# A change to a kernel

A Trainium2 kernel in raw Bass. Each change is traced through the code before it is run; then its result is given, and at the end why.

## The inputs

From the reference program:

~~~python
kernel_name = 'mk_cond_seq_d2_seqx_r4_797be2'
~~~

The reference program's inputs, by name, type and shape:

~~~text
x: float32 [8, 256, 256]
cond_256: float32 [8, 64]
fside_BxS_0: float32 [8, 256]
L0_cond_Wd: float32 [128, 256]
L0_cond_bd: float32 [128]
L0_cond_Wu: float32 [256, 128]
L0_cond_bu: float32 [256]
L0_cond_Wdd: float32 [32768, 64]
L0_cond_bdd: float32 [32768]
L0_cond_Wdu: float32 [32768, 64]
L0_cond_bdu: float32 [32768]
L1_cond_W_t1: float32 [256, 64]
L1_cond_b_t1: float32 [256]
L1_cond_W_t2: float32 [256, 256]
L1_cond_b_t2: float32 [256]
L1_cond_W_c: float32 [1536, 256]
L1_cond_b_c: float32 [1536]
L1_cond_W_qkv: float32 [768, 256]
L1_cond_b_qkv: float32 [768]
L1_cond_W_o: float32 [256, 256]
L1_cond_b_o: float32 [256]
L1_cond_W_f1: float32 [1024, 256]
L1_cond_b_f1: float32 [1024]
L1_cond_W_f2: float32 [256, 1024]
L1_cond_b_f2: float32 [256]
~~~

## The kernel

This version passes the check below. Parts that the changes do not touch are left out, as marked.

~~~python
import concourse.bass as bass
from concourse import mybir
from contextlib import ExitStack
FP32 = mybir.dt.float32
F32R = mybir.dt.float32r
ALU = mybir.AluOpType
ACT = mybir.ActivationFunctionType
AX = mybir.AxisListType
B = 8
P = 256
D = 256
BN = 128
HC = 64
NH, DH = 16, 16
F = 1024
KT = D // 128
# ... lines 17 to 20 left out
G, HALF, PP = 2, 2, 4
SET = G * HALF
STK = 3 * DH
# ... lines 24 to 31 left out
C_BC = C_EMB + KT * B
# ... lines 33 to 35 left out
T_G1, T_QB, T_KB, T_VB, T_G2, T_F1 = 0, 2, 4, 6, 8, 10
NPAR = 18
NPAR_A = 6
# ... lines 39 to 42 left out
B_Q, B_K, B_V = 1, 2, 0
M0, M1 = 3, 4
VAL = 5
X, Y = 6, 7
F1_BANKS = (Y, X, Y, X)
def build(nc, x_tok, x_feat, cols_in, hbd_in, ident_in, base_in, small_w, wc_in, wqkv_in, wf1_in, wdelta_in,
          wf2_in, wo_in, rows_in, bcrow_in, out):
    ctx = ExitStack()
    with ctx:
        def sb(name, shape, dt=FP32):
            return ctx.enter_context(nc.sbuf_tensor(name, shape, dt))
        def sem(name):
            return ctx.enter_context(nc.semaphore(name))
        wqkv = [sb(f"wqkv_{p}", [128, KT, 3 * D], F32R) for p in ("hi", "lo")]
        wo = [sb(f"wo_{p}", [128, KT, D], F32R) for p in ("hi", "lo")]
        wf1 = [sb(f"wf1_{p}", [128, KT, F], F32R) for p in ("hi", "lo")]
        wf2 = [sb(f"wf2_{p}", [128, FT, D], F32R) for p in ("hi", "lo")]
        k_stack = [sb(f"k_stack{i}", [128, PP, G, P], F32R) for i in range(2)]
        q_stack = [sb(f"q_stack{i}", [128, HALF, PP, G, P], F32R) for i in range(2)]
# ... lines 62 to 67 stand in the diff
        qk_parts = g_hi[:, :, :].rearrange("p (w h g) n -> p w h g n", w=2, h=2)
        arena = sb("arena", [128, 6656])
        wc = arena[:, 0:3072].rearrange("p (k n) -> p k n", k=KT)
        wqkv_f = arena[:, 3072:4608].rearrange("p (k n) -> p k n", k=KT)
        wt1 = arena[0:HC, 4608:4864]
        wt2 = arena[:, 4864:5376].rearrange("p (k n) -> p k n", k=KT)
        cond_t = arena[0:HC, 5376:5376 + B]
        wf1_f = ring[:, NCHUNK % RING, :].rearrange("p (k n) -> p k n", k=KT)
        def tile(at):
            return arena[:, at:at + 512].rearrange("p (t n) -> p t n", t=2)
        x_in = [tile(0), tile(512)]
        a2y = tile(1024)
        xT = tile(1536)
        h1 = tile(2048)
        h2 = tile(2560)
        o_tok = tile(3072)
        a12 = [tile(3584), tile(4096)]
        v_aug = [arena[:, 4608 + i * 1024:5632 + i * 1024].rearrange("p (t h n) -> p t h n", t=TT, h=NH)
                 for i in range(2)]
        o_aug = sb("o_aug", [128, SET, P])
# ... lines 88 to 91 left out
        wd_cur = base[:, 768:1024].rearrange("p (k n) -> p k n", k=KT)
        a1bo = base[:, 0:256]
        a2bf2 = base[:, 256:512]
        h1T = [sb(f"h1T_{p}", [128, KT, P], F32R) for p in ("hi", "lo")]
        h2T = [sb(f"h2T_{p}", [128, KT, P], F32R) for p in ("hi", "lo")]
        oT = [sb(f"oT_{p}", [128, KT, P], F32R) for p in ("hi", "lo")]
# ... lines 98 to 102 left out
        par_a = sb("par_a", [128, NPAR_A])
        par_t = [sb(f"par_t{i}", [128, NPAR - NPAR_A]) for i in range(2)]
        s1 = sb("s1", [128, KT, B])
        z2 = sb("z2", [128, KT, B])
        s2 = sb("s2", [128, KT, B])
        mod = sb("mod", [128, 8, B])
        negmax = sb("negmax", [128, TT, NH])
        negmaxT = sb("negmaxT", [NH, P], F32R)
# ... lines 111 to 116 left out
        mv2 = sb("mv2", [128, TT, 2])
        ve1 = sb("ve1", [128, TT])
        ve2 = sb("ve2", [128, TT])
# ... lines 120 to 125 stand in the diff
        qk_scr = nc.dram_tensor("qk_scr", (2, 128, 3, G * P), FP32).ap()
        a_scr = nc.dram_tensor("a_scr", (B, 2 * D), FP32).ap()
# ... lines 128 to 134 stand in the diff
        (pe_cond, act_cond, dve_cond, w_hi, w_lo, init_done, pool_init, ones_set) = map(sem, (
            "pe_cond", "act_cond", "dve_cond", "w_hi", "w_lo", "init_done", "pool_init",
            "ones_set"))
        (xb_ready, wd_ready, pa_ready, pt_ready, down_done, relu_ready, up_done, x1_ready, st1_ready, rs1_ready,
         h1_ready, h1tr_done, h1T_hi, h1T_lo, q_done, q_hi, q_lo, k_done, k_hi, k_lo, v_done, v_ready) = map(sem, (
            "xb_ready", "wd_ready", "pa_ready", "pt_ready", "down_done", "relu_ready", "up_done", "x1_ready",
            "st1_ready", "rs1_ready", "h1_ready", "h1tr_done", "h1T_hi", "h1T_lo", "q_done", "q_hi", "q_lo",
            "k_done", "k_hi", "k_lo", "v_done", "v_ready"))
        (q_saved, k_saved, q_stacked, k_stacked, sm_done, sm_read, mtr_done, negmaxT_ready, m_stacked, st_done,
         exp_done, pv_done, o_copied, otr_done, rden_ready, o_ready, ontr_done, oT_hi, oT_lo, wo_done) = map(sem, (
# ... lines 145 to 147 left out
        (abias_ready, x2base_ready, a1o_ready, x2_ready, st2_ready, rs2_ready, h2_ready, x2b_ready, h2tr_done, h2T_hi,
         h2T_lo, f1_done, gelu_done, g_hi_done, g_lo_done, f2_done, a2y_ready, x3_ready, ve1_ready, ve2_ready,
         bns1_ready, bns2_ready) = map(sem, (
            "abias_ready", "x2base_ready", "a1o_ready", "x2_ready", "st2_ready", "rs2_ready", "h2_ready", "x2b_ready",
            "h2tr_done", "h2T_hi", "h2T_lo", "f1_done", "gelu_done", "g_hi_done", "g_lo_done", "f2_done",
            "a2y_ready", "x3_ready", "ve1_ready", "ve2_ready",
            "bns1_ready", "bns2_ready"))
        def nth(b, n, k):
            return b * n + k
        def real(b):
            return not isinstance(b, int) or 0 <= b < B
        def later(b, n=1):
            return not isinstance(b, int) or b >= n
# ... lines 161 to 164 left out
        def _(sp):
            def load_chunk(n):
# ... lines 167 to 170 left out
                sp.dma_start(ring[:, n % RING, 0:src.shape[1]], src).then_inc(ld_ring[n % RING], 16)
            def load_front(b, par_):
                if later(b):
                    sp.wait_ge(down_done, nth(b, 1, 0))
                sp.dma_start(xT, x_feat[bass.ds(b, 1)].rearrange("o (k p) n -> p (o k) n", p=128)).then_inc(ld_xT, 16)
                if later(b, 2):
                    sp.wait_ge(x1_saved, nth(b - 1, 16, 0))
# ... lines 178 to 180 left out
            def save_x1(b, par_):
                sp.wait_ge(x1_ready, nth(b, 1, 1))
                sp.dma_start(x1_scr[bass.ds(b, 1)].rearrange("o (t p) n -> p (o t) n", p=128), x_in[par_])\
                  .then_inc(x1_saved, 16)
            def store(b, par_):
                sp.wait_ge(x3_ready, nth(b, 1, 1))
                sp.dma_start(out[bass.ds(b, 1)].rearrange("o (t p) n -> p (o t) n", p=128), x2[par_])\
                  .then_inc(stored, 16)
            def load_residual(b, par_):
                if later(b, 2):
                    sp.wait_ge(stored, nth(b - 1, 16, 0))
                if not real(b + 2):
                    sp.wait_ge(x1_saved, nth(b, 16, 16))
                sp.dma_start(x2[par_], x1_scr[bass.ds(b, 1)].rearrange("o (t p) n -> p (o t) n", p=128))\
                  .then_inc(ld_x2, 16)
                sp.dma_start(a12[par_].rearrange("p t n -> p (t n)"),
                             a_scr[bass.ds(b, 1), :].to_broadcast([128, 2 * D])).then_inc(ld_a12, 16)
            def save_qk(b, w, hi, lo, saved, stacked):
# ... lines 199 to 201 left out
                sp.wait_ge(hi, nth(b, 1, 1))
                sp.dma_start(qk_scr[w, :, first:second + 1:second - first],
                             qk_parts[:, w, 0].rearrange("p g n -> p (g n)").unsqueeze(1)
                             .to_broadcast([128, 2, G * P]).bitcast(FP32)).then_inc(saved, 16)
                sp.wait_ge(lo, nth(b, 1, 1))
                sp.dma_start(qk_scr[w, :, last], qk_parts[:, w, 1].rearrange("p g n -> p (g n)").bitcast(FP32))\
                  .then_inc(saved, 16)
            def stack(b, w, dst, saved, done):
                sp.wait_ge(saved, nth(b, 32, 32))
                for half in range(HALF):
                    at = half * STK
                    to = dst[at:at + STK, half] if w == 0 else dst[at:at + STK]
                    for part in range(3):
                        sp.dma_start(to[part * DH:(part + 1) * DH].rearrange("d j g n -> d j (g n)").bitcast(FP32),
                                     qk_scr[w, half * 64:half * 64 + 64, part].rearrange("(j d) n -> d j n", d=DH))\
                          .then_inc(done, 16)
            def phase1(i, par_):
                if real(i + 2):
                    load_front(i + 2, par_)
                if real(i + 1):
                    save_qk(i + 1, 0, q_hi, q_lo, q_saved, q_stacked)
                if real(i):
                    sp.wait_ge(negmaxT_ready, nth(i, 1, 1))
                    sp.dma_start(q_stack[par_][MROW:MROW + 1].rearrange("o a j g n -> o (a j g) n").bitcast(FP32),
                                 negmaxT[:, :].bitcast(FP32)).then_inc(m_stacked, 16)
                if real(i + 1):
                    save_qk(i + 1, 1, k_hi, k_lo, k_saved, k_stacked)
                    stack(i + 1, 0, q_stack[1 - par_], q_saved, q_stacked)
                    stack(i + 1, 1, k_stack[1 - par_], k_saved, k_stacked)
            def phase2(i, par_):
                if real(i - 2):
                    store(i - 2, par_)
                if real(i):
                    load_residual(i, par_)
                if real(i + 2):
                    save_x1(i + 2, par_)
# ... lines 238 to 250 left out
            sp.dma_start(rows[:, :, :], rows_in).then_inc(ld_rows, 16)
# ... lines 252 to 260 left out
            sp.wait_ge(dve_cond, 3)
            sp.dma_start(a_scr, a_sb[:, :]).then_inc(a_saved, 16)
            save_x1(0, 0)
# ... lines 264 to 270 stand in the diff
            save_qk(1, 0, q_hi, q_lo, q_saved, q_stacked)
            save_qk(1, 1, k_hi, k_lo, k_saved, k_stacked)
            stack(1, 0, q_stack[1], q_saved, q_stacked)
# ... lines 274 to 279 left out
            phase2(0, 0)
            phase1(1, 1)
            phase2(1, 1)
            with sp.Fori(2, B - 3, 2) as j:
                for u in range(2):
                    phase1(j + u, u)
                    phase2(j + u, u)
            for i in range(B - 2, B + 2):
                phase1(i, i % 2)
                phase2(i, i % 2)
            sp.wait_ge(stored, 16 * B)
        @block.gpsimd
        def _(pool):
            def rstd(b, st_ready, mv, ve, ve_ready, rs, rs_ready):
                pool.wait_ge(st_ready, nth(b, 1, 1))
                pool.tensor_tensor(ve[:, :], mv[:, :, 1], eps[:, :], ALU.add).then_inc(ve_ready, 1)
                pool.wait_ge(ve_ready, nth(b, 1, 1))
                pool.tensor_tensor(rs[:, :], ve[:, :], neghalf[:, :], ALU.pow).then_inc(rs_ready, 1)
            def biased(b, par_):
                pool.wait_ge(ld_x, nth(b, 16, 16))
                pool.tensor_tensor(x_in[par_], x_in[par_], one(rows[:, 0, :]), ALU.add).then_inc(xb_ready, 1)
            def rstd_front(b):
                rstd(b, st1_ready, mv1, ve1, ve1_ready, rs1, rs1_ready)
            def residual(b, par_):
                if later(b):
                    pool.wait_ge(x2b_ready, nth(b, 1, 0))
                pool.wait_ge(ld_a12, nth(b, 16, 16))
                pool.tensor_tensor(a1bo, a12[par_][:, 0, :], rows[:, 1, :], ALU.mult).then_inc(abias_ready, 1)
                pool.tensor_tensor(a2bf2, a12[par_][:, 1, :], rows[:, 2, :], ALU.mult).then_inc(abias_ready, 1)
                pool.wait_ge(ld_x2, nth(b, 16, 16))
                pool.wait_ge(abias_ready, nth(b, 2, 1))
                pool.tensor_tensor(x2[par_], x2[par_], one(a1bo), ALU.add).then_inc(x2base_ready, 1)
            def residual_end(b, par_):
                rstd(b, st2_ready, mv2, ve2, ve2_ready, rs2, rs2_ready)
# ... lines 314 to 345 stand in the diff
                act.wait_ge(down_done, nth(b, 1, 1))
                if isinstance(b, int) and b == 1:
                    act.wait_ge(up_done, 1)
                act.activation(downT, PS[:, at, 0:P], ACT.Relu, bias=cols[:, C_BD:C_BD + 1]).then_inc(relu_ready, 1)
            def tiles(out, at, func, column=None, scale=False):
                for f in range(KT):
                    kw = {} if column is None else {"scale" if scale else "bias": column(f)}
                    last = act.activation(out[:, f, :], PS[:, at, f * P:(f + 1) * P], func, **kw)
                return last
# ... lines 355 to 365 stand in the diff
                    act.wait_ge(q_saved, nth(b, 32, 0))
                tiles(qk_parts[:, 0, 0], B_Q, ACT.Identity, lambda f: par_a[:, T_QB + f:T_QB + f + 1]).then_inc(q_hi, 1)
            def k_high(b):
                act.wait_ge(k_done, nth(b, 1, 1))
                if later(b):
                    act.wait_ge(k_saved, nth(b, 32, 0))
                tiles(qk_parts[:, 1, 0], B_K, ACT.Identity, lambda f: par_a[:, T_KB + f:T_KB + f + 1]).then_inc(k_hi, 1)
            def copy_v(b, par_):
                act.wait_ge(v_done, nth(b, 1, 1))
                for t in range(TT):
                    last = act.activation(v_aug[par_][:, t, :, 0:DH],
                                          PS[:, B_V, t * D:(t + 1) * D].rearrange("p (h n) -> p h n", n=DH), ACT.Copy)
                last.then_inc(v_ready, 1)
            def copy_negmax(i):
                act.wait_ge(mtr_done, nth(i, 1, 1))
                if later(i):
                    act.wait_ge(m_stacked, nth(i, 16, 0))
                act.activation(negmaxT[:, :], PS[0:NH, X, 0:P], ACT.Copy).then_inc(negmaxT_ready, 1)
            def copy_o(i, pair_):
# ... lines 385 to 390 stand in the diff
                    q_high(b)
                if real(a):
                    copy_o(a, 1)
                if real(i):
                    copy_negmax(i)
# ... lines 396 to 401 stand in the diff
                    tiles(oT[0], M0, ACT.Identity, lambda f: par_t[1 - par_][:, f:f + 1]).then_inc(oT_hi, 1)
                if real(c):
                    for m in range(4):
                        act.wait_ge(f1_done, nth(c, 4, m + 1))
                        for f in range(2):
                            col = T_F1 - NPAR_A + 2 * m + f
# ... lines 408 to 413 stand in the diff
                    if real(a):
                        h2T_high(a, 1 - par_)
                    return
                if real(c):
                    act.wait_ge(g_lo_done, nth(c, 4, 4))
                for n in range(ST_STEPS):
                    s, j = n // SET_STEPS, n % SET_STEPS
                    act.wait_ge(st_done, nth(i, ST_STEPS, n + 1))
                    if s >= 2 and j == 0:
                        act.wait_ge(pv_done, nth(i, SET, s - 1))
                    act.activation(probs[s % 2][:, j].rearrange("p t q -> p (t q)"), bank(n % S_BANKS), ACT.Exp,
                                   scale=DH ** -0.5).then_inc(exp_done, 1)
                    if n == 0 and real(i + 2):
                        relu(i + 2, X)
                    if n == 3 and real(a):
                        h2T_high(a, 1 - par_)
                    if n == 11:
                        copy_o(i, 0)
                    if n == 12 and real(i + 2):
                        h1T_high(i + 2, X)
            def copy_delta(n):
# ... lines 435 to 437 left out
                act.activation(dtmp[:, n % 2, :], bank(n % 2), ACT.Copy).then_inc(delta_copied, 1)
            def weights_high(n, w):
                act.wait_ge(ld_ring[n % RING], 16 * (n // RING + 1))
                size = w[0].shape[1] * w[0].shape[2]
                act.activation(w[0][:, :, :].rearrange("p k n -> p (k n)"), ring[:, n % RING, 0:size], ACT.Copy)\
# ... lines 443 to 445 left out
            for f in range(KT):
                last = act.activation(s1[:, f, :], PS[:, M1, f * B:(f + 1) * B], ACT.Silu,
# ... lines 448 to 454 left out
            act.activation(wqkv[0][:, :, :], wqkv_f, ACT.Copy).then_inc(w_hi, 1)
            for n in range(2, NCHUNK // 2):
                copy_delta(n)
                if n == 5:
                    relu(0, X)
            relu(1, Y)
            h1T_high(0, X)
# ... lines 462 to 464 left out
            h1T_high(1, Y)
            weights_high(NCHUNK, wf1)
            q_high(1)
            k_high(1)
            copy_v(1, 1)
# ... lines 470 to 475 stand in the diff
            phase2(1, 1)
            with act.Fori(2, B - 3, 2) as j:
                for u in range(2):
                    phase1(j + u, u)
                    phase2(j + u, u)
            for i in range(B - 2, B + 2):
                phase1(i, i % 2)
                phase2(i, i % 2)
        @block.vector
        def _(dve):
            def cut(lo, x, hi):
                return dve.tensor_tensor(lo, x, hi.bitcast(FP32), ALU.subtract)
            def stats(b, x, ready, bn, bn_ready, mv, st_ready):
                dve.wait_ge(ready, nth(b, 1, 1))
# ... lines 490 to 497 left out
            def normalise(b, h, x, mv, rs, rs_ready, h_ready):
                dve.wait_ge(rs_ready, nth(b, 1, 1))
                for t in range(TT):
                    last = dve.tensor_scalar(h[:, t, :], x[:, t, :], mv[:, t, 0:1], rs[:, t:t + 1],
                                             ALU.subtract, ALU.mult)
                last.then_inc(h_ready, 1)
            def low_part(b, hi_ready, lo_ready, lo, hi, at, column, op):
                dve.wait_ge(hi_ready, nth(b, 1, 1))
                for f in range(KT):
                    last = dve.scalar_tensor_tensor(lo[:, f, :], PS[:, at, f * P:(f + 1) * P], column(f),
                                                    hi[:, f, :].bitcast(FP32), op, ALU.subtract)
                last.then_inc(lo_ready, 1)
            def adapter_down(b):
                if later(b):
                    dve.wait_ge(down_done, nth(b, 1, 0))
                dve.tensor_copy(wd_cur, w_ad[:, bass.ds(b, 1), 0:D].rearrange("p o (k n) -> p (o k) n", k=KT))\
                   .then_inc(wd_ready, 1)
            def parameters_a(b):
                if later(b):
                    dve.wait_ge(k_hi, nth(b, 1, 0))
                    dve.wait_ge(k_lo, nth(b, 1, 0))
                dve.tensor_copy(par_a[:, :], par[:, bass.ds(b, 1), 0:NPAR_A].rearrange("p o n -> p (o n)"))\
                   .then_inc(pa_ready, 1)
            def x1_stats(b, par_, at):
                dve.wait_ge(up_done, nth(b, 1, 1))
                dve.wait_ge(xb_ready, nth(b, 1, 1))
                dve.tensor_tensor(x_in[par_], bank(at).rearrange("p (t n) -> p t n", t=TT), x_in[par_], ALU.add)\
                   .then_inc(x1_ready, 1)
                stats(b, x_in[par_], x1_ready, bn1, bns1_ready, mv1, st1_ready)
            def norm1(b, par_):
# ... lines 528 to 538 stand in the diff
            def k_low(b):
                low_part(b, k_hi, k_lo, qk_parts[:, 1, 1], qk_parts[:, 1, 0], B_K,
                         lambda f: par_a[:, T_KB + f:T_KB + f + 1], ALU.add)
            def o_divided(a, par_):
                dve.wait_ge(otr_done, nth(a, 1, 1))
                o4 = PS[:, M0:M0 + 2, :].rearrange("p t (h n) -> p t h n", n=32)
                dve.reciprocal(rden[:, :, :], o4[:, :, :, DH]).then_inc(rden_ready, 1)
                dve.wait_ge(rden_ready, nth(a, 1, 1))
                for t in range(TT):
                    last = dve.tensor_tensor(o_tok[:, t, :].rearrange("p (h n) -> p h n", n=DH), o4[:, t, :, 0:DH],
                                             rden[:, t, :].unsqueeze(2).to_broadcast([128, NH, DH]), ALU.mult)
                last.then_inc(o_ready, 1)
            def residual(a, par_):
                dve.wait_ge(wo_done, nth(a, 1, 1))
                dve.wait_ge(x2base_ready, nth(a, 1, 1))
                dve.tensor_tensor(h2, bank(M1).rearrange("p (t n) -> p t n", t=TT), one(a12[par_][:, 0, :]), ALU.mult)\
                   .then_inc(a1o_ready, 1)
                dve.wait_ge(a1o_ready, nth(a, 1, 1))
                dve.tensor_tensor(x2[par_], x2[par_], h2, ALU.add).then_inc(x2_ready, 1)
            def gelu_cut(c, m):
                dve.wait_ge(gelu_done, nth(c, 4, m + 1))
                two = slice(2 * m, 2 * m + 2)
                dve.tensor_copy(g_hi[:, two, :], gelu_f[:, two, :]).then_inc(g_hi_done, 1)
                dve.wait_ge(g_hi_done, nth(c, 4, m + 1))
# ... lines 563 to 573 stand in the diff
                    q_low(b)
                if real(a):
                    if later(a, 2):
# ... lines 577 to 586 stand in the diff
                        dve.wait_ge(q_saved, nth(b, 32, 32))
                    gelu_cut(c, 0)
                if real(a):
                    residual(a, 1 - par_)
                if real(c):
                    gelu_cut(c, 1)
                if real(a):
                    stats(a, x2[1 - par_], x2_ready, bn2, bns2_ready, mv2, st2_ready)
                if real(c):
                    if real(b):
                        dve.wait_ge(k_saved, nth(b, 32, 32))
                    gelu_cut(c, 2)
                if real(a):
                    normalise(a, h2, x2[1 - par_], mv2, rs2, rs2_ready, h2_ready)
                if real(c):
                    gelu_cut(c, 3)
                if real(i + 2):
                    adapter_down(i + 2)
                    parameters_a(i + 2)
            def row_max(b, n):
                s, t, j = n // 4, n // 2 % 2, 2 * (n % 2)
                g, half = s // HALF, s % HALF
                at = half * PP * G + j * G + g
                dve.wait_ge(sm_done, nth(b, SM_STEPS, n + 1))
                dve.tensor_reduce(negmax[:, t, at:at + G + 1:G], bank(M0 + n % 2).rearrange("p (j n) -> p j n", j=2),
                                  AX.X, ALU.max, negate=True).then_inc(sm_read, 1)
            def phase2(i, par_):
                a, c = i - 1, i - 2
                if real(c):
                    mlp_end(c, par_)
                for n in range(SM_STEPS):
                    if real(i + 1):
# ... lines 619 to 630 stand in the diff
            dve.wait_ge(pe_cond, 2)
            for f in range(KT):
                last = dve.scalar_tensor_tensor(z2[:, f, :], PS[:, VAL, f * B:(f + 1) * B], cols[:, C_BT2 + f:C_BT2 + f + 1],
                                                cols[:, C_EMB + f * B:C_EMB + (f + 1) * B], ALU.add, ALU.add)
            last.then_inc(dve_cond, 1)
            def add_delta(n):
                w = n // 4
                if n == 0:
                    dve.scalar_tensor_tensor(base[:, 0:512], base[:, 512:1024], DELTA_SCALE, base[:, 0:512],
                                             ALU.mult, ALU.add).then_inc(init_done, 1)
# ... lines 641 to 643 left out
                dve.scalar_tensor_tensor(w_ad[:, :, c0:c0 + 64].rearrange("p b c -> p c b"),
                                         bank(2 + n % 2).rearrange("p (c b) -> p c b", b=B), DELTA_SCALE,
                                         base[:, c0:c0 + 64].unsqueeze(2).to_broadcast([128, 64, B]),
                                         ALU.mult, ALU.add).then_inc(delta_ready, 1)
            def weights_low(n, w):
                size = w[0].shape[1] * w[0].shape[2]
                dve.wait_ge(w_hi, 2 + n - NCHUNK)
                cut(w[1][:, :, :].rearrange("p k n -> p (k n)"), ring[:, n % RING, 0:size],
# ... lines 652 to 654 left out
            dve.tensor_tensor(mod[:, :, :], PS[:, M1, 0:8 * B].rearrange("p (c b) -> p c b", b=B),
                              cols[:, C_BC:C_BC + 8 * B].rearrange("p (c b) -> p c b", b=B), ALU.add).then_inc(dve_cond, 1)
            dve.wait_ge(pe_cond, 4)
            dve.wait_ge(ld_wc, 32)
            dve.tensor_tensor(a_sb[:, :], PS[0:B, VAL, :], a_sb[:, :], ALU.add).then_inc(dve_cond, 1)
            add_delta(1)
            dve.wait_ge(w_hi, 1)
            cut(wqkv[1][:, :, :], wqkv_f, wqkv[0][:, :, :]).then_inc(w_lo, 1)
            dve.wait_ge(dve_cond, 2)
            dve.tensor_copy(par[:, :, T_G1:T_G1 + 2].rearrange("p b c -> p c b"), mod[:, 0:2, :])
            dve.tensor_copy(par[:, :, T_G2:T_G2 + 2].rearrange("p b c -> p c b"), mod[:, 4:6, :])
            dve.wait_ge(pe_cond, 5)
            dve.tensor_tensor(par[:, :, T_QB:T_QB + 6].rearrange("p b c -> p c b"),
                              PS[:, M1, 0:6 * B].rearrange("p (c b) -> p c b", b=B),
                              cols[:, C_BQKV:C_BQKV + 6 * B].rearrange("p (c b) -> p c b", b=B), ALU.add).then_inc(dve_cond, 1)
# ... lines 670 to 679 left out
                add_delta(n)
                if n == 6:
                    adapter_down(1)
# ... lines 683 to 694 stand in the diff
            dve.wait_ge(pe_cond, 6)
            dve.tensor_tensor(par[:, :, T_F1:T_F1 + FT].rearrange("p b c -> p c b"),
                              PS[:, VAL, 0:FT * B].rearrange("p (c b) -> p c b", b=B),
                              cols[:, C_BF1:C_BF1 + FT * B].rearrange("p (c b) -> p c b", b=B), ALU.add).then_inc(dve_cond, 1)
# ... lines 699 to 705 left out
            phase2(0, 0)
            phase1(1, 1)
            phase2(1, 1)
            with dve.Fori(2, B - 3, 2) as j:
                for u in range(2):
                    phase1(j + u, u)
                    phase2(j + u, u)
            for i in range(B - 2, B + 2):
                phase1(i, i % 2)
                phase2(i, i % 2)
        @block.tensor
        def _(pe):
            def three(out, terms, first=True, last=True, **kw):
                n = len(terms)
                for i, (lhs, rhs) in enumerate(terms):
                    for a, c in ((0, 0), (0, 1), (1, 0)):
                        m = pe.matmul(out, lhs[a], rhs[c], start=first and i == 0 and a == c == 0,
                                      stop=last and i == n - 1 and a == 1, **kw)
                return m
            def pair(x, *at):
                return [p[at] for p in x]
            full = slice(None)
            def down(b, at):
                pe.wait_ge(ld_xT, nth(b, 16, 16))
                pe.wait_ge(wd_ready, nth(b, 1, 1))
                for k in range(KT):
                    m = pe.matmul(PS[:, at, 0:P], wd_cur[:, k, :], xT[:, k, :], start=k == 0, stop=k == KT - 1)
                m.then_inc(down_done, 1)
            def up(b, at):
                pe.wait_ge(relu_ready, nth(b, 1, 1))
                for t in range(TT):
                    m = pe.matmul(PS[:, at, t * D:(t + 1) * D], downT[:, t * 128:(t + 1) * 128],
                                  w_ad[:, bass.ds(b, 1), D:2 * D].rearrange("p o n -> p (o n)"), start=True, stop=True)
                m.then_inc(up_done, 1)
            def transpose4(out, x):
                for f in range(KT):
                    for t in range(TT):
                        m = pe.transpose(out[:, f * P + t * 128:f * P + (t + 1) * 128], x[:, t, f * 128:(f + 1) * 128],
                                         ident[:, :])
                return m
            def h1_transpose(b, at):
                pe.wait_ge(h1_ready, nth(b, 1, 1))
                transpose4(bank(at), h1).then_inc(h1tr_done, 1)
# ... lines 749 to 760 stand in the diff
                    m = three(PS[:, B_V, t * D:(t + 1) * D],
                              [(pair(h1T, full, k, c), pair(wqkv, full, k, slice(2 * D, 3 * D))) for k in range(KT)])
                m.then_inc(v_done, 1)
            def negmax_transpose(i):
                pe.wait_ge(sm_read, nth(i, SM_STEPS, SM_STEPS))
                for t in range(TT):
                    m = pe.transpose(PS[0:NH, X, t * 128:(t + 1) * 128], negmax[:, t, :], ident[:, :])
                m.then_inc(mtr_done, 1)
            def o_transpose(a):
                pe.wait_ge(o_copied, nth(a, 2, 2))
                for t in range(TT):
                    for s in range(SET):
                        m = pe.transpose(PS[:, M0 + t, s * 128:(s + 1) * 128], o_aug[:, s, t * 128:(t + 1) * 128],
                                         ident[:, :])
                m.then_inc(otr_done, 1)
            def o_back(a):
                pe.wait_ge(o_ready, nth(a, 1, 1))
                transpose4(bank(M0), o_tok).then_inc(ontr_done, 1)
            def project_o(a):
                pe.wait_ge(oT_hi, nth(a, 1, 1))
                pe.wait_ge(oT_lo, nth(a, 1, 1))
                for t in range(TT):
                    c = slice(t * 128, (t + 1) * 128)
                    m = three(PS[:, M1, t * D:(t + 1) * D],
                              [(pair(oT, full, k, c), pair(wo, full, k, full)) for k in range(KT)])
                m.then_inc(wo_done, 1)
            def mlp_in(c, m4):
                if m4 == 0:
                    pe.wait_ge(h2T_hi, nth(c, 1, 1))
                    pe.wait_ge(h2T_lo, nth(c, 1, 1))
                elif m4 >= 2:
                    pe.wait_ge(gelu_done, nth(c, 4, m4 - 1))
                for f in range(2):
                    col = slice((2 * m4 + f) * 128, (2 * m4 + f + 1) * 128)
                    m = three(PS[:, F1_BANKS[m4], f * P:(f + 1) * P],
                              [(pair(wf1, full, k, col), pair(h2T, full, k, full)) for k in range(KT)])
                m.then_inc(f1_done, 1)
            def mlp_out(c):
                for k in range(FT):
                    if k % 2 == 0:
                        pe.wait_ge(g_lo_done, nth(c, 4, k // 2 + 1))
                    for t in range(TT):
                        col = slice(t * 128, (t + 1) * 128)
                        m = three(PS[:, VAL, t * D:(t + 1) * D],
                                  [(pair((g_hi, g_lo), full, k, col), pair(wf2, full, k, full))],
                                  first=k == 0 and t == 0, last=k == FT - 1, skip_group_check=True)
                m.then_inc(f2_done, 1)
            def max_step(b, par_, n):
# ... lines 809 to 813 left out
                if n == 1 and later(b, 2):
# ... lines 815 to 817 left out
                for p in range(2):
                    m = pe.matmul(PS[:, M0 + n % 2, p * P:(p + 1) * P],
# ... lines 820 to 822 left out
            def score_step(b, par_, n):
# ... lines 824 to 827 left out
                for t in range(TT):
                    m = pe.matmul(PS[:, n % S_BANKS, t * P:(t + 1) * P],
# ... lines 830 to 832 left out
            def values(b, par_, s, t):
# ... lines 834 to 837 left out
                for j in range(PP):
                    m = pe.matmul(PS[32 * j:32 * j + 32, VAL, s % 2 * P:(s % 2 + 1) * P],
# ... lines 840 to 843 left out
            def phase1(i, par_):
                b, a, c = i + 1, i - 1, i - 2
                if real(b):
# ... lines 847 to 868 stand in the diff
                    mlp_in(c, 1)
                if real(a):
                    project_o(a)
                if real(c):
                    mlp_in(c, 2)
                    mlp_in(c, 3)
                    mlp_out(c)
            def phase2(i, par_):
                a, c = i - 1, i - 2
                if not real(i):
                    if real(a):
                        h2_transpose(a)
                        pe.wait_ge(a2y_ready, nth(c, 1, 1))
                    return
                if real(i + 1):
                    pe.wait_ge(q_lo, nth(i + 1, 1, 1))
                    pe.wait_ge(k_lo, nth(i + 1, 1, 1))
                    pe.wait_ge(v_ready, nth(i + 1, 1, 1))
                pe.wait_ge(m_stacked, nth(i, 16, 16))
                for n in range(ST_STEPS):
                    score_step(i, par_, n)
                    if n == 0 and real(i + 2):
                        down(i + 2, X)
                    if real(i + 1):
                        max_step(i + 1, 1 - par_, n)
                    if n == 2 and real(a):
                        h2_transpose(a)
                    if n == 3 and real(i + 2):
                        up(i + 2, X)
                    if n == 9 and real(i + 2):
                        h1_transpose(i + 2, X)
                    s, t = (n - 5) // SET_STEPS, (n - 5) % SET_STEPS
                    if n >= 5 and t < TT:
                        if n == 5 and real(c):
                            pe.wait_ge(a2y_ready, nth(c, 1, 1))
                        values(i, par_, s, t)
            def delta_chunk(n):
# ... lines 906 to 910 left out
                for k in range(KH):
                    for j in range(2):
                        at = 32 * (2 * half + j)
# ... lines 914 to 924 left out
            def columns(at, tiles, w, x):
                for c in range(tiles):
                    for k in range(KT):
                        m = pe.matmul(PS[:, at, c * B:(c + 1) * B], w[:, k, c * 128:(c + 1) * 128],
                                      x[:, k, :], start=k == 0, stop=k == KT - 1)
# ... lines 930 to 932 left out
            for f in range(KT):
                m = pe.matmul(PS[:, M1, f * B:(f + 1) * B], wt1[:, f * 128:(f + 1) * 128], cond_t, start=True, stop=True)
# ... lines 935 to 937 left out
            columns(VAL, KT, wt2, s1).then_inc(pe_cond, 1)
# ... lines 939 to 944 left out
            for k in range(KT):
                m = pe.matmul(PS[0:B, VAL, :], s2[:, k, :], wc[:, k, 4 * D:6 * D], start=k == 0, stop=k == KT - 1)
# ... lines 947 to 954 left out
            for n in range(3, NCHUNK // 2):
# ... lines 956 to 958 left out
                if n == 5:
                    down(0, X)
                if n == 7:
                    down(1, Y)
            delta_transpose(NCHUNK // 2 - 1)
            pe.wait_ge(delta_ready, NCHUNK // 2)
            up(0, X)
            up(1, Y)
            h1_transpose(0, X)
# ... lines 968 to 975 stand in the diff
            pe.wait_ge(dve_cond, 3)
            columns(VAL, 8, wf1_f, mod[:, 6:8, :]).then_inc(pe_cond, 1)
            pe.wait_ge(h1T_hi, 2)
            pe.wait_ge(h1T_lo, 2)
# ... lines 980 to 987 stand in the diff
            negmax_transpose(0)
            pe.wait_ge(ones_set, 2)
            pe.wait_ge(dve_cond, 5)
            phase2(0, 0)
            pe.wait_ge(w_lo, 4)
            phase1(1, 1)
            phase2(1, 1)
            with pe.Fori(2, B - 3, 2) as j:
                for u in range(2):
                    phase1(j + u, u)
                    phase2(j + u, u)
            for i in range(B - 2, B + 2):
                phase1(i, i % 2)
                phase2(i, i % 2)
# ... lines 1002 to 1051 left out
~~~

## The check

Each version is built for the chip and then run in the instruction-level simulator with its race detector on. The run must end, and the outputs must be finite and agree with the reference within bounds. A version can fail by a data race, a semaphore race, a deadlock, NaN or inf, wrong values, a read of memory that it has not written, or a refusal by the build. The simulator fills memory that was never written with NaN and refuses most reads of bytes that still belong to an earlier tile.

## Change 1, to the kernel above

~~~diff
--- before.py
+++ after.py
@@ -62,6 +62,7 @@
         ring = sb("ring", [128, RING, CHUNK])
         probs = [ring[:, i, :].rearrange("p (j t q) -> p j t q", j=PP, t=TT) for i in range(2)]
         gelu_f = ring[:, 0, :].rearrange("p (f n) -> p f n", f=FT)
+        h1T_f, h2T_f = [ring[:, 2, i * 512:(i + 1) * 512].rearrange("p (k n) -> p k n", k=KT) for i in (2, 3)]
         x2 = [ring[:, 2, i * 512:(i + 1) * 512].rearrange("p (t n) -> p t n", t=TT) for i in range(2)]
         g_hi = sb("g_hi", [128, FT, P], F32R)
         g_lo = sb("g_lo", [128, FT, P], F32R)
@@ -120,6 +121,7 @@
         rs1 = sb("rs1", [128, TT])
         rs2 = sb("rs2", [128, TT])
         a_sb = sb("a_sb", [B, 2 * D])
+        scrap = sb("scrap", [128, 2])
         PS = ctx.enter_context(nc.psum_tensor("PS", [128, 8, 512], FP32))
         def bank(n):
             return PS[:, n, :]
@@ -128,7 +130,8 @@
         x1_scr = nc.dram_tensor("x1_scr", (B, P, D), FP32).ap()
         (ld_const, ld_small, ld_wc, ld_wqkv, ld_wf1, ld_x, ld_xT, ld_a12, stored, a_saved) = map(sem, (
             "ld_const", "ld_small", "ld_wc", "ld_wqkv", "ld_wf1", "ld_x", "ld_xT", "ld_a12", "stored", "a_saved"))
-        ld_rows, ld_x2, x1_saved = map(sem, ("ld_rows", "ld_x2", "x1_saved"))
+        (ld_rows, ld_x2, x1_saved, h1T_f_ready, h2T_f_ready) = map(sem, (
+            "ld_rows", "ld_x2", "x1_saved", "h1T_f_ready", "h2T_f_ready"))
         ld_ring = [sem(f"ld_ring{i}") for i in range(RING)]
         (delta_done, delta_copied, deltaT_done, delta_ready) = map(sem, (
             "delta_done", "delta_copied", "deltaT_done", "delta_ready"))
@@ -264,7 +267,7 @@
             save_x1(1, 1)
             save_qk(0, 0, q_hi, q_lo, q_saved, q_stacked)
             save_qk(0, 1, k_hi, k_lo, k_saved, k_stacked)
-            sp.wait_ge(pool_init, 4)
+            sp.wait_ge(pool_init, 5)
             stack(0, 0, q_stack[0], q_saved, q_stacked)
             stack(0, 1, k_stack[0], k_saved, k_stacked)
             load_front(2, 0)
@@ -314,32 +317,52 @@
                 pool.wait_ge(h2_ready, nth(b, 1, 1))
                 pool.wait_ge(abias_ready, nth(b, 2, 2))
                 pool.tensor_tensor(x2[par_], x2[par_], one(a2bf2), ALU.add).then_inc(x2b_ready, 1)
-            def phases(i, par_):
+            def mlp_end(c, par_):
+                pool.wait_ge(a2y_ready, nth(c, 1, 1))
+                pool.wait_ge(x2b_ready, nth(c, 1, 1))
+                pool.tensor_tensor(x2[par_], x2[par_], a2y, ALU.add).then_inc(x3_ready, 1)
+            def low(b, lo, whole, hi, ready, lo_ready):
+                pool.wait_ge(ready, nth(b, 1, 1))
+                pool.tensor_tensor(lo[:, :, :], whole, hi[:, :, :].bitcast(FP32), ALU.subtract).then_inc(lo_ready, 1)
+            def phase1(i, par_):
                 if real(i - 1):
                     residual(i - 1, 1 - par_)
                 if real(i + 2):
                     biased(i + 2, par_)
                 if real(i - 1):
                     residual_end(i - 1, 1 - par_)
+            def phase2(i, par_):
+                if real(i - 2):
+                    mlp_end(i - 2, par_)
+                if real(i - 1):
+                    low(i - 1, h2T[1], h2T_f, h2T[0], h2T_f_ready, h2T_lo)
                 if real(i + 2):
                     rstd_front(i + 2)
+                    low(i + 2, h1T[1], h1T_f, h1T[0], h1T_f_ready, h1T_lo)
             pool.memset(neghalf[:, :], -0.5).then_inc(pool_init, 1)
+            pool.memset(scrap[:, :], 0.0).then_inc(pool_init, 1)
             pool.memset(eps[:, :], EPS).then_inc(pool_init, 1)
             for i in range(2):
                 pool.memset(q_stack[i][:, :, :, :, :].bitcast(FP32), 0.0).then_inc(pool_init, 1)
             pool.wait_ge(ld_rows, 16)
-            pool.wait_ge(pool_init, 4)
+            pool.wait_ge(pool_init, 5)
             biased(0, 0)
             biased(1, 1)
             rstd_front(0)
             rstd_front(1)
-            phases(0, 0)
-            phases(1, 1)
+            low(0, h1T[1], h1T_f, h1T[0], h1T_f_ready, h1T_lo)
+            low(1, h1T[1], h1T_f, h1T[0], h1T_f_ready, h1T_lo)
+            biased(2, 0)
+            phase2(0, 0)
+            phase1(1, 1)
+            phase2(1, 1)
             with pool.Fori(2, B - 3, 2) as j:
                 for u in range(2):
-                    phases(j + u, u)
-            for i in range(B - 2, B + 1):
-                phases(i, i % 2)
+                    phase1(j + u, u)
+                    phase2(j + u, u)
+            for i in range(B - 2, B + 2):
+                phase1(i, i % 2)
+                phase2(i, i % 2)
         @block.scalar
         def _(act):
             def relu(b, at):
@@ -355,11 +378,13 @@
             def h1T_high(b, at):
                 act.wait_ge(h1tr_done, nth(b, 1, 1))
                 act.wait_ge(pa_ready, nth(b, 1, 1))
-                tiles(h1T[0], at, ACT.Copy, lambda f: par_a[:, T_G1 + f:T_G1 + f + 1], scale=True).then_inc(h1T_hi, 1)
+                for out_, done in ((h1T[0], h1T_hi), (h1T_f, h1T_f_ready)):
+                    tiles(out_, at, ACT.Copy, lambda f: par_a[:, T_G1 + f:T_G1 + f + 1], scale=True).then_inc(done, 1)
             def h2T_high(b, par_):
                 act.wait_ge(h2tr_done, nth(b, 1, 1))
-                tiles(h2T[0], Y, ACT.Copy, lambda f: par_t[par_][:, T_G2 - NPAR_A + f:T_G2 - NPAR_A + f + 1],
-                      scale=True).then_inc(h2T_hi, 1)
+                for out_, done in ((h2T[0], h2T_hi), (h2T_f, h2T_f_ready)):
+                    tiles(out_, Y, ACT.Copy, lambda f: par_t[par_][:, T_G2 - NPAR_A + f:T_G2 - NPAR_A + f + 1],
+                          scale=True).then_inc(done, 1)
             def q_high(b):
                 act.wait_ge(q_done, nth(b, 1, 1))
                 if later(b):
@@ -385,6 +410,8 @@
                 act.wait_ge(pv_done, nth(i, SET, 2 * pair_ + 2))
                 act.activation(o_aug[:, 2 * pair_:2 * pair_ + 2, :].rearrange("p s n -> p (s n)"), bank(VAL), ACT.Copy)\
                    .then_inc(o_copied, 1)
+            def table(func):
+                act.activation(scrap[:, 1:2], scrap[:, 0:1], func)
             def phase1(i, par_):
                 b, a, c = i + 1, i - 1, i - 2
                 if real(b):
@@ -396,6 +423,8 @@
                 if real(b):
                     k_high(b)
                     copy_v(b, 1 - par_)
+                if real(c):
+                    table(ACT.Gelu_apprx_tanh)
                 if real(a):
                     act.wait_ge(ontr_done, nth(a, 1, 1))
                     act.wait_ge(pt_ready, nth(a, 1, 1))
@@ -408,6 +437,8 @@
                             last = act.activation(gelu_f[:, 2 * m + f, :], PS[:, F1_BANKS[m], f * P:(f + 1) * P],
                                                   ACT.Gelu_apprx_tanh, bias=par_t[par_][:, col:col + 1])
                         last.then_inc(gelu_done, 1)
+                    if real(i):
+                        table(ACT.Exp)
             def phase2(i, par_):
                 a, c = i - 1, i - 2
                 if not real(i):
@@ -470,6 +501,7 @@
             weights_high(NCHUNK + 1, wf2)
             weights_high(NCHUNK + 2, wo)
             copy_negmax(0)
+            act.wait_ge(pool_init, 5)
             act.wait_ge(w_lo, 4)
             phase2(0, 0)
             phase1(1, 1)
@@ -528,11 +560,6 @@
                 if later(b):
                     dve.wait_ge(h1tr_done, nth(b, 1, 0))
                 normalise(b, h1, x_in[par_], mv1, rs1, rs1_ready, h1_ready)
-            def h1T_low(b, at):
-                low_part(b, h1T_hi, h1T_lo, h1T[1], h1T[0], at, lambda f: par_a[:, T_G1 + f:T_G1 + f + 1], ALU.mult)
-            def h2T_low(b, par_):
-                low_part(b, h2T_hi, h2T_lo, h2T[1], h2T[0], Y,
-                         lambda f: par_t[par_][:, T_G2 - NPAR_A + f:T_G2 - NPAR_A + f + 1], ALU.mult)
             def q_low(b):
                 low_part(b, q_hi, q_lo, qk_parts[:, 0, 1], qk_parts[:, 0, 0], B_Q,
                          lambda f: par_a[:, T_QB + f:T_QB + f + 1], ALU.add)
@@ -563,11 +590,10 @@
                 cut(g_lo[:, two, :], gelu_f[:, two, :], g_hi[:, two, :]).then_inc(g_lo_done, 1)
             def mlp_end(c, par_):
                 dve.wait_ge(f2_done, nth(c, 1, 1))
+                if later(c):
+                    dve.wait_ge(x3_ready, nth(c, 1, 0))
                 dve.tensor_tensor(a2y, bank(VAL).rearrange("p (t n) -> p t n", t=TT), one(a12[par_][:, 1, :]), ALU.mult)\
                    .then_inc(a2y_ready, 1)
-                dve.wait_ge(a2y_ready, nth(c, 1, 1))
-                dve.wait_ge(x2b_ready, nth(c, 1, 1))
-                dve.tensor_tensor(x2[par_], x2[par_], a2y, ALU.add).then_inc(x3_ready, 1)
             def phase1(i, par_):
                 b, a, c = i + 1, i - 1, i - 2
                 if real(b):
@@ -577,10 +603,11 @@
                         dve.wait_ge(gelu_done, nth(a - 1, 4, 0))
                     dve.tensor_copy(par_t[1 - par_][:, :], par[:, bass.ds(a, 1), NPAR_A:NPAR].rearrange("p o n -> p (o n)"))\
                        .then_inc(pt_ready, 1)
+                if real(a):
+                    o_divided(a, 1 - par_)
                 if real(b):
                     k_low(b)
                 if real(a):
-                    o_divided(a, 1 - par_)
                     low_part(a, oT_hi, oT_lo, oT[1], oT[0], M0, lambda f: par_t[1 - par_][:, f:f + 1], ALU.add)
                 if real(c):
                     if real(b):
@@ -619,12 +646,8 @@
                         row_max(i + 1, n)
                     if n == 4 and real(i + 2):
                         x1_stats(i + 2, par_, X)
-                    if n == 5 and real(a):
-                        h2T_low(a, 1 - par_)
                     if n == 6 and real(i + 2):
                         norm1(i + 2, par_)
-                    if n == 12 and real(i + 2):
-                        h1T_low(i + 2, X)
             for i in range(2):
                 dve.memset(k_stack[i][MROW:MROW + 1].bitcast(FP32), 1.0).then_inc(ones_set, 1)
             dve.wait_ge(ld_const, 16 * 4)
@@ -683,12 +706,10 @@
             x1_stats(0, 0, X)
             norm1(0, 0)
             x1_stats(1, 1, Y)
-            h1T_low(0, X)
             norm1(1, 1)
             q_low(0)
             k_low(0)
             parameters_a(1)
-            h1T_low(1, Y)
             weights_low(NCHUNK, wf1)
             q_low(1)
             k_low(1)
@@ -749,12 +770,18 @@
             def h2_transpose(a):
                 pe.wait_ge(h2_ready, nth(a, 1, 1))
                 transpose4(bank(Y), h2).then_inc(h2tr_done, 1)
-            def project_qk(w, at, done):
-                for g in range(G):
-                    c = slice((w * G + g) * 128, (w * G + g + 1) * 128)
-                    m = three(PS[:, at, g * P:(g + 1) * P],
-                              [(pair(wqkv, full, k, c), pair(h1T, full, k, full)) for k in range(KT)])
-                m.then_inc(done, 1)
+            def project_tile(w, at, g):
+                c = slice((w * G + g) * 128, (w * G + g + 1) * 128)
+                return three(PS[:, at, g * P:(g + 1) * P],
+                             [(pair(wqkv, full, k, c), pair(h1T, full, k, full)) for k in range(KT)])
+            def project_q():
+                project_tile(0, B_Q, 0)
+                project_tile(0, B_Q, 1).then_inc(q_done, 1)
+            def project_k(between=None):
+                project_tile(1, B_K, 0)
+                if between is not None:
+                    o_transpose(between)
+                project_tile(1, B_K, 1).then_inc(k_done, 1)
             def project_v():
                 for t in range(TT):
                     c = slice(t * 128, (t + 1) * 128)
@@ -847,22 +874,21 @@
                     pe.wait_ge(h1T_hi, nth(b, 1, 1))
                     pe.wait_ge(h1T_lo, nth(b, 1, 1))
                     pe.wait_ge(exp_done, nth(a, ST_STEPS, ST_STEPS - 2))
-                    project_qk(0, B_Q, q_done)
+                    project_q()
                 if real(a):
                     values(a, 1 - par_, SET - 1, 0)
                     values(a, 1 - par_, SET - 1, 1)
                 if real(i):
                     negmax_transpose(i)
                 if real(b):
-                    project_qk(1, B_K, k_done)
+                    project_k(between=a)
+                    project_v()
+                elif real(a):
+                    o_transpose(a)
                 if real(a):
-                    o_transpose(a)
-                if real(b):
-                    project_v()
+                    o_back(a)
                 if real(c):
                     mlp_in(c, 0)
-                if real(a):
-                    o_back(a)
                 if real(c):
                     if real(i):
                         pe.wait_ge(negmaxT_ready, nth(i, 1, 1))
@@ -968,8 +994,8 @@
             pe.wait_ge(h1T_hi, 1)
             pe.wait_ge(h1T_lo, 1)
             pe.wait_ge(w_lo, 1)
-            project_qk(0, B_Q, q_done)
-            project_qk(1, B_K, k_done)
+            project_q()
+            project_k()
             project_v()
             h1_transpose(1, Y)
             pe.wait_ge(ld_ring[NCHUNK % RING], 16 * (NCHUNK // RING + 1))
@@ -980,8 +1006,8 @@
             pe.wait_ge(q_lo, 1)
             pe.wait_ge(k_lo, 1)
             pe.wait_ge(v_ready, 1)
-            project_qk(0, B_Q, q_done)
-            project_qk(1, B_K, k_done)
+            project_q()
+            project_k()
             project_v()
             for n in range(SM_STEPS):
                 max_step(0, 0, n)
~~~

### Trace

1. The diff in order.
- `h1T_f`, `h2T_f`: views of `ring[:, 2, ...]`, columns 1024:1536 and 1536:2048.
- `scrap` [128, 2], 8 bytes per partition. New semaphores `h1T_f_ready`, `h2T_f_ready`.
- SP waits `pool_init` 5 instead of 4.
- Pool: `phases` split into `phase1`/`phase2`; gains `mlp_end`, `low`, a memset of `scrap`, and an unrolled prologue with `biased(2, 0)`.
- ACT: `h1T_high`/`h2T_high` write twice, the second time in fp32; `table` added; wait on `pool_init` 5.
- DVE: `h1T_low`, `h2T_low` and the final add removed; a `x3_ready` wait added; `o_divided` moved before `k_low`.
- PE: `project_qk` split, `o_transpose` placed between the K tiles, `o_back` moved before `mlp_in(c, 0)`.

2. Shapes. `probs` splits a ring slot as 4 x 2 x 256 and `gelu_f` as 8 x 256, so CHUNK = 2048. The views for i = 2, 3 end at 2048, in bounds, and do not meet `x2` (columns 0:1024). The Pool operands are SBUF only, so its lack of a PSUM port is respected. ACT reads PSUM and writes fp32 to SBUF.

3. How many ring slots exist? The RING line is left out. The buffers can be summed per partition:
- wqkv 12288, wo 4096, wf1 16384, wf2 16384: 49152.
- k_stack 16384, q_stack 32768, g_hi/g_lo 16384: 114688.
- arena 26624, o_aug 4096, base 4096: 149504.
- h1T, h2T, oT 12288: 161792.
- w_ad (8 x 512 fp32) 16384: 178176.
- rows 3072, negmaxT 1024, a_sb 2048, ident 512, and about 2.4 KB of small ones: roughly 187000.

The Trainium skill's SBUF page gives about 208 KiB (212992) usable. Four slots (32768) would exceed it and three (24576) fit; `ring[:, 2]` needs at least three. So RING = 3 is strongly indicated. The sum lies near the limit, but the left-out small shapes prevent an exact total; growth is 8 bytes before any padding.

4. How many chunks? The delta loop reaches n = 7, `delta_ready` is awaited at NCHUNK // 2, and each `add_delta` covers 64 of the 512 adapter columns. So NCHUNK // 2 = 8 and NCHUNK = 16. With RING = 3, `wf1` is chunk 16 in slot 1, `wf2` is chunk 17 in slot 2, and `wo` is chunk 18 in slot 0. `wf2` has 8 x 256 = 2048 columns, so it fills all of slot 2.

5. Who uses slot 2 when `h1T_f` is first written? ACT's order is `relu(1, Y)`, `h1T_high(0, X)`, ..., `h1T_high(1, Y)`, `weights_high(NCHUNK, wf1)`, `q_high(1)`, `k_high(1)`, `copy_v(1, 1)`, ..., `weights_high(NCHUNK + 1, wf2)`. The last reads `ring[:, 2, 0:2048]` after `ld_ring[2]` reaches 16 * (17 // 3 + 1) = 96. Both `h1T_high` calls stand before that and write columns 1024:1536 of the same slot.

6. Does a wait separate them from the DMA? `h1T_high` waits on `h1tr_done` and `pa_ready` only. The DMA `sp.dma_start(ring[:, n % RING, 0:src.shape[1]], src)` writes the slot for chunk 17. The waits of `load_chunk` are left out; the slot's previous reader is the delta matmuls on chunk 14, which finish before `up(0, X)`. Nothing in the diff makes the load wait for `h1T_lo`, or `h1T_high` wait for `ld_ring[2]`.
- If the DMA lands before ACT writes, columns 1024:1536 of `wf2` (k = 4, 5) are overwritten before `weights_high` copies them.
- If it lands between ACT's write and Pool's `low`, `h1T_lo` is computed from weights.
- Overlap is two unordered writers of the same bytes.

A load held back until after `low(1, ...)` would escape this. Its issue line is among the left-out lines, but the diff moves no load, and the old code had no user of slot 2 at this time to hold it back for.

7. Could four slots save it? Then `wo` (512 columns) would be in slot 2, columns 0:512, and would not overlap. Step 3 makes that unlikely.

8. Steady state of `h1T_f`: written by ACT at n == 12 for i+2, read by Pool `low(i + 2, ...)`. The next write follows the next `h1tr_done`; PE issues that transpose after `pe.wait_ge(h1T_lo, ...)` in `phase1`. Ordered. `h2T_f` closes likewise through `mlp_in`'s wait on `h2T_lo`.

9. PSUM after removing the DVE reads of X and Y. PE waits `h1T_hi` and `h1T_lo` before `negmax_transpose` reuses X; `h1T_lo` follows `h1T_f_ready`, so both ACT readings are done. For Y, `mlp_in(c, 0)` waits `h2T_lo`.

10. PE and DVE reorder, i = 2: `o_transpose(1)` waits `o_copied` 4. ACT reaches `copy_o(1, 1)` after `q_high(3)`, which needs `q_done` and the earlier batches' `q_saved`. `values(..., 3, 1)` precedes on PE. DVE's `o_divided` needs `otr_done`, issued before the second K tile, and `k_low` follows. M0 and M1 were released by the `sm_read` wait in `negmax_transpose`. No cycle. `o_back` waits `o_ready`, which follows DVE's reading of M0.

11. Final add on Pool: `x3_ready` is waited on before `a2y` is rewritten. `x2b_ready` comes from Pool's own earlier queue and is waited on, which covers separate Q7 cores. The store waits `x3_ready`. Pool's tail runs to B + 1, reaching `mlp_end(7)`; trips 0 and 1 are unrolled with `biased(2, 0)` replacing `phase1(0)`.

12. `scrap` is written by the Pool memset. All five increments are needed for the value 5, and ACT waits for 5 before the first `table`. ACT only writes `scrap[:, 1:2]` and never reads it.

13. Weighing. Steady-state ordering closes. The fault left is in setup: `h1T_f` lies over the slot that holds `wf2`'s staging. Both the ACT write against the DMA and Pool's read against the DMA are unordered in the printed lines. It rests on RING = 3, inferred from space. The race detector would be expected to meet it before any values are compared; corrupted `wf2` would come second. The forecast is a data race on ring slot 2 during setup.

Verdict before the run: it fails with a data race (chance of passing: 30 in 100).

### Result

The version failed with a data race.

~~~text
RaceCondition: Single-core race (core 0)
WRITE(ring) without proper synchronization with prior op WRITE(ring) that updates ld_ring2 to 96, but this WRITE only waited on ld_ring2 >= 80. The prior op is SDMA packets on HWDGE queue of SP (qSPDynamicHW) engines 0,1,2,3,4,5,6,7,8,9,10,11,12,13,14,15 (#30 on engine 0).
Prior Instruction I-99 :  SP DMACopy wait:S[delta_done]>=15 out=[dt.float32@ring_set+4096:[[6144, 128], [1, 2048]]] in=[dt.float32@wf2_in_set:[[2048, 128], [1, 2048]]] queue=qSPDynamicHW mode=Copy oob_is_err=True cce_op=AluOpType.bypass single_packet=False ant_dge_precooked=True  update:S[ld_ring2]+=16
Current Instruction I-651 : ACT Activation out=[dt.float32@ring_set+5120:[[6144, 128], [1, 256]]] in=[dt.float32@PS_set+3072:[[4096, 128], [1, 256]], 0, dt.float32@par_a_set:[[6, 128], [1, 1]], 0] func=ActivationFunctionType.Copy 
~~~

## Trying a fix

Steps 5 and 6 found this. I-99 writes ring slot 2 and takes ld_ring2 to 96; I-651, the activation into h1T_f at column 1024, waited only for 80. h1T_f needs bytes outside the staging slot; o_tok's place is idle whenever h1T_f lives, once wqkv_f is read.

~~~diff
--- before.py
+++ after.py
@@ -63,5 +63,5 @@
         probs = [ring[:, i, :].rearrange("p (j t q) -> p j t q", j=PP, t=TT) for i in range(2)]
         gelu_f = ring[:, 0, :].rearrange("p (f n) -> p f n", f=FT)
-        h1T_f, h2T_f = [ring[:, 2, i * 512:(i + 1) * 512].rearrange("p (k n) -> p k n", k=KT) for i in (2, 3)]
+        h2T_f = ring[:, 2, 1536:2048].rearrange("p (k n) -> p k n", k=KT)
         x2 = [ring[:, 2, i * 512:(i + 1) * 512].rearrange("p (t n) -> p t n", t=TT) for i in range(2)]
         g_hi = sb("g_hi", [128, FT, P], F32R)
@@ -82,5 +82,5 @@
         h1 = tile(2048)
         h2 = tile(2560)
-        o_tok = tile(3072)
+        o_tok = h1T_f = tile(3072)
         a12 = [tile(3584), tile(4096)]
         v_aug = [arena[:, 4608 + i * 1024:5632 + i * 1024].rearrange("p (t h n) -> p t h n", t=TT, h=NH)
@@ -490,4 +490,6 @@
                     relu(0, X)
             relu(1, Y)
+            act.wait_ge(w_lo, 1)
+            act.wait_ge(pe_cond, 5)
             h1T_high(0, X)
             q_high(0)
~~~

ACT waits for ontr_done before it rewrites the shared place, and PE waits for h1T_lo before otr_done lets DVE write o_tok. In setup w_lo 1 and pe_cond 5 release wqkv_f; that pe_cond 5 covers its PE reads is likely, but rests on left-out lines. h2T_f stays on slot 2, where w_lo 4 already guards it. No space is added. A fault hidden behind the first race is the main remaining risk. Chance of passing: 79 in 100.

The patched version passed the check.

In the simulator the race is gone and the check met no second fault; the patched version was not run on a chip. It cures the fault: `h1T_f` leaves the staging slot. No run tested the waits for `w_lo` and `pe_cond` alone, and `pe_cond` 5 guessed at left-out lines. `h1T_f` and `o_tok` can no longer be live together. Bytes outside the staging slot are not the only possible cure: the load could instead wait for `h1T_lo` 2. Whether SP would then hold back something that `h1T_lo` 2 needs depends on left-out lines, and no run tried it.

## Why change 1 failed

The Trainium skill's DMA page says that only the full semaphore count means the data landed; a new writer of the bytes must be ordered after the load and after the staging's reader, unless the load itself is ordered after the new writer and its readers. Before the change nothing wrote these columns in setup but the loads, and DVE cut the low part of `h1T` straight from PSUM.

A chip can be harmed too (not run): if the load lands first, ACT overwrites `wf2` rows k = 4, 5 before they are copied; if it lands between ACT's write and Pool's `low`, the low part is cut from weights.

The trace in hindsight. The forecast was right, and steps 5 and 6 decided it. Step 3 took RING = 3 from a space sum with left-out shapes; the pitch 6144 = 3 x 2048 confirms it and closes the doubt of step 7. Step 6 left the load's issue point open because its line is left out; the message settles it, since it names the load I-99 as the prior op of I-651, the write into `h1T_f` that comes before its `low`. The trace named no second fault, and the patched version showed none.

To carry over. When a new view is laid over a staging ring, list the loads still due into that slot during setup and check, for each of them, that the new writer is ordered after the load and its consumer, or that the load is ordered after the new writer and its readers. A wait for the new writer's own input is not enough unless it brings one of these orders with it.
